# A change to a kernel

A Trainium2 kernel in Tile for eight cores. Each change is traced through the code before it is run; then its result is given, and at the end why.

## The inputs

From the reference program:

~~~python
kernel_name = 'mk_adj_preln_d1_adj_1024_ce7db2'
_drawn_inputs = setup_float32
def setup_float32(seed: int = 0):
    np.random.seed(seed)
    _w = jnp.asarray
    def _rec_inputs():
        import jax
        import jax.numpy as jnp
        _gk = jax.random.key(0)
        x = -0.0003929 + 0.9999 * jax.random.normal(jax.random.fold_in(_gk, 1), (32, 512, 1024), jnp.float32)
        _w = (1.0 + jnp.arange(512, dtype=jnp.float32)) ** -0.5
        _w = _w / _w.mean()
        _pij = jnp.clip(0.0078125 * _w[:, None] * _w[None, :], 0.0, 1.0)
        _a = jax.random.uniform(jax.random.fold_in(_gk, 2), (512, 512)) < _pij
        _a = jnp.logical_or(_a, jnp.swapaxes(_a, -1, -2))
        _a = jnp.logical_or(_a, jnp.eye(512, dtype=bool))
        _af = _a.astype(jnp.float32)
        _af = _af * jax.random.uniform(jax.random.fold_in(_gk, 3), (512, 512), jnp.float32, 0.05, 0.198159)
        adj = _af
        return x, adj
    x, adj = _rec_inputs()
    def _L0_gnn_setup():
        import jax, jax.numpy as jnp
        import numpy as np
        NEG_SLOPE = 0.01
        key = jax.random.key(0)
        k1, k2, k3, k4, k5 = jax.random.split(key, 5)
        B, C, N, O = (32, 512, 1024, 512)
        x = jax.random.normal(k1, (B, C, N), dtype=jnp.float32)
        wq = jax.random.normal(k2, (C,), dtype=jnp.float32) * (1.0 / np.sqrt(C))
        wk = jax.random.normal(k3, (C,), dtype=jnp.float32) * (1.0 / np.sqrt(C))
        wm = jax.random.normal(k4, (O, C), dtype=jnp.float32) * (1.0 / np.sqrt(C))
        bm = jax.random.normal(k5, (O,), dtype=jnp.float32) * 0.01
        return {'x': x, 'wq': wq, 'wk': wk, 'wm': wm, 'bm': bm}
    _L0_gnn_all = _L0_gnn_setup()
    _L0_gnn_in = {k: v for k, v in _L0_gnn_all.items() if k in ('wq', 'wk', 'bm', )}
    del _L0_gnn_all
    return {
        "x": x,
        "adj": adj,
        "L0_gnn_wq": _L0_gnn_in["wq"],
        "L0_gnn_wk": _L0_gnn_in["wk"],
        "L0_gnn_bm": _L0_gnn_in["bm"],
    }
def setup_float32(seed=0):
    import zlib
    import numpy as np
    out = dict(_drawn_inputs(seed))
    spreads = {}
    factors = {'L0_gnn_wq': 8.0, 'L0_gnn_wk': 8.0, 'L0_gnn_bm': 6.631}
    for name, (base, spread) in spreads.items():
        noise = np.random.default_rng([zlib.crc32(name.encode()), seed]).standard_normal(out[name].shape)
        drawn = base * np.exp(spread * noise) if base else spread * noise
        out[name] = jnp.asarray(drawn.astype(out[name].dtype))
    for name, factor in factors.items():
        out[name] = (out[name] * factor).astype(out[name].dtype)
    return out
def setup_inputs():
    return {k: jnp.asarray(v).astype(jnp.bfloat16) for k, v in setup_float32(0).items()}
~~~

## The kernel

This version passes the check below.

~~~python
from concourse import mybir, bass
from concourse.libnrt import CoreAddress, logical_to_physical_core_id, get_dma_mask_from_physical
from concourse.masks import make_identity
BF, F32 = mybir.dt.bfloat16, mybir.dt.float32
ALU = mybir.AluOpType
ACT = mybir.ActivationFunctionType
AX = mybir.AxisListType
ENG = mybir.EngineType
NB, CT, NT, OT, N = 4, 4, 8, 4, 1024
NSLOT = 3
SLOPE = 0.01
def input_shard_spec():
    return {"x": (("core_a", "core_b", "hbm"), None, None)}
def route(arm, r):
    me = arm.logical % 8
    phys = logical_to_physical_core_id(arm.logical - me + r, arm.node_id_4)
    at = CoreAddress.from_physical(phys)
    mask = get_dma_mask_from_physical(arm.pa.phys, phys)
    return dict(pid=at.pnc, routing_id=at.rid, dma_engine_mask=mask)
def lanes(arm, r):
    return bin(route(arm, r)["dma_engine_mask"]).count("1")
def kernel(tc, ins, outs):
    nc = tc.nc
    x, out = ins["x"], outs[0]
    with (
        tc.sbuf_pool(name="const", bufs=1) as cp,
        tc.sbuf_pool(name="data", bufs=2) as dp,
        tc.sbuf_pool(name="small", bufs=4) as sp,
        tc.psum_pool(name="pz", bufs=2) as pz,
        tc.psum_pool(name="py", bufs=2) as py,
        tc.psum_pool(name="pm", bufs=1) as pm,
    ):
        land = [[cp.tile([128, N], BF, name=f"land{s}_{t}") for t in range(NSLOT)] for s in range(7)]
        flat = [t[:] for s in land for t in s]
        with tc.collective(replica_groups=[list(range(8))], shared_outs=flat, sems=8 * NSLOT) as cc:
            with tc.manual_schedule(engines={ENG.PE, ENG.DVE, ENG.Activation, ENG.Pool}):
                body(tc, nc, ins, out, x, cp, dp, sp, pz, py, pm, land, flat, cc)
def body(tc, nc, ins, out, x, cp, dp, sp, pz, py, pm, land, flat, cc):
    V, S, P = nc.vector, nc.scalar, nc.tensor
    xs = [cp.tile([128, CT, N], BF, name=f"x{b}") for b in range(NB)]
    adj = cp.tile([128, OT, 512], BF, name="adj")
    rows = cp.tile([12, 128], BF, name="rows")
    def load0(c):
        nc.sync.dma_start(out=xs[0][:, c], in_=x[0, c * 128:(c + 1) * 128, :])
    def load_adj(h):
        nc.sync.dma_start(out=adj[:, 2 * h:2 * h + 2], in_=ins["adj"][h * 256:(h + 1) * 256, :].rearrange("(t p) c -> p t c", p=128))
    load0(0)
    for i, k in enumerate(("L0_gnn_wq", "L0_gnn_wk", "L0_gnn_bm")):
        nc.sync.dma_start(out=rows[i * 4:(i + 1) * 4, :], in_=ins[k][:].rearrange("(t p) -> t p", p=128))
    load0(1)
    load_adj(0)
    load0(2)
    load0(3)
    load_adj(1)
    for b in range(1, NB):
        nc.sync.dma_start(out=xs[b][:], in_=x[b].rearrange("(t p) n -> p t n", p=128))
    identf = cp.tile([128, 128], F32, name="identf")
    make_identity(nc, identf[:])
    ident = cp.tile([128, 128], BF, name="ident")
    ones = cp.tile([128, 128], BF, name="ones")
    mhalf = cp.tile([128, CT], F32, name="mhalf")
    warm = cp.tile([128, 1], F32, name="warm")
    V.memset(mhalf[:], -0.5)
    S.activation(warm[:], mhalf[:, 0:1], ACT.Exp)
    V.memset(ones[:], 1.0)
    H, Y, E, ST = {}, {}, {}, {}
    def stats(b, c):
        if b not in ST:
            ST[b] = {k: sp.tile([128, CT] + w, F32, name=k, bufs=2) for k, w in (("mv", [2]), ("ve", []), ("nm", []), ("rs", []), ("nmr", []))}
        st = sp.tile([128, 2, 6], F32, name="bnst")
        for i in range(2):
            V.bn_stats(out=st[:, i], in_=xs[b][:, c, i * 512:(i + 1) * 512])
        V.bn_aggr(out=ST[b]["mv"][:, c], in_=st[:])
    def hid_dve(b, c):
        if b not in H:
            H[b] = dp.tile([128, CT, N], BF, name="h")
        V.tensor_scalar(H[b][:, c], xs[b][:, c], ST[b]["rs"][:, c:c + 1], ST[b]["nmr"][:, c:c + 1], ALU.mult, ALU.add)
        V.tensor_scalar(H[b][:, c], H[b][:, c], 0.0, None, ALU.max)
    def rsq(b, c0, c1, fast=False):
        t, s, G = ST[b], slice(c0, c1), nc.gpsimd
        W = V if fast else G
        W.tensor_scalar(t["ve"][:, s], t["mv"][:, s, 1], 1e-5, None, ALU.add)
        W.tensor_scalar(t["nm"][:, s], t["mv"][:, s, 0], -1.0, None, ALU.mult)
        G.tensor_tensor(t["rs"][:, s], t["ve"][:, s], mhalf[:, s], ALU.pow)
        G.tensor_tensor(t["nmr"][:, s], t["nm"][:, s], t["rs"][:, s], ALU.mult)
    def hid(b, c):
        if b not in H:
            H[b] = dp.tile([128, CT, N], BF, name="h")
        S.activation(H[b][:, c], xs[b][:, c], ACT.Relu, bias=ST[b]["nmr"][:, c:c + 1], scale=ST[b]["rs"][:, c:c + 1])
    def qk(b):
        E[b] = {}
        ps = pm.tile([128, NT, 2], F32, name="misc")
        for n in range(NT):
            for c in range(CT):
                P.matmul(ps[:, n], H[b][:, c, n * 128:(n + 1) * 128], wqk[:, c], start=c == 0, stop=c == CT - 1)
        qk_fin(b, ps)
    def qk_fin(b, ps):
        t = sp.tile([128, NT, 2], F32, name="qksb", bufs=2)
        V.tensor_copy(out=t[:], in_=ps[:])
        m = sp.tile([128, 1], F32, name="qmp", bufs=2)
        V.tensor_reduce(out=m[:], in_=t[:, :, 0], axis=AX.X, op=ALU.max)
        E[b].update(qk=t, m=m)
    def qmax_pe(b):
        ps = pm.tile([128, 128], F32, name="misc")
        P.transpose(ps[:], E[b]["m"][:].to_broadcast([128, 128]), identf[:])
        E[b]["T"] = ps
    def qmax(b):
        e, t = E[b], E[b]["qk"]
        g = sp.tile([128, 1], F32, name="qmg", bufs=2)
        V.tensor_reduce(out=g[:], in_=e["T"][:], axis=AX.X, op=ALU.max)
        tm = sp.tile([128, NT], F32, name="tm", bufs=2)
        V.tensor_scalar(tm[:], t[:, :, 1], g[:], 0.0, ALU.add, ALU.max)
        nq = sp.tile([128, 2], F32, name="nq", bufs=2)
        V.tensor_scalar(nq[:, 0:1], g[:], -1.0, None, ALU.mult)
        V.tensor_scalar(nq[:, 1:2], g[:], -SLOPE, None, ALU.mult)
        d = sp.tile([128, NT], BF, name="dcol", bufs=2)
        S.activation(d[:], tm[:], ACT.Exp, scale=SLOPE - 1.0)
        e.update(nq=nq, d=d)
    def qexp(b):
        e, t = E[b], E[b]["qk"]
        a = sp.tile([128, NT], F32, name="acol", bufs=2)
        S.activation(a[:], t[:, :, 0], ACT.Exp, bias=e["nq"][:, 0:1])
        cc_ = sp.tile([128, NT], F32, name="ccol", bufs=2)
        S.activation(cc_[:], t[:, :, 0], ACT.Exp, bias=e["nq"][:, 1:2], scale=SLOPE)
        e.update(a=a, c=cc_)
    def bcast(b, col, name, fast=False):
        e = E[b]
        e[name] = dp.tile([128, N], BF, name=name)
        ps = pm.tile([128, NT, 128], BF, name="bc")
        for n in range(NT):
            P.transpose(ps[:, n], e[col][:, n:n + 1].to_broadcast([128, 128]), ident[:])
        if fast:
            V.tensor_copy(out=e[name][:], in_=ps[:].rearrange("p t m -> p (t m)"))
        else:
            S.copy(out=e[name][:], in_=ps[:].rearrange("p t m -> p (t m)"))
    def soft(b, n):
        e = E[b]
        e[n] = dp.tile([128, N], BF, name=f"e{n}")
        V.tensor_scalar(e[n][:], e["D"][:], e["c"][:, n:n + 1], e["a"][:, n:n + 1], ALU.mult, ALU.max)
    def psum_e(b, k):
        e = E[b]
        if k < 4:
            e["s", k] = dp.tile([128, N], BF, name=f"s{k}", bufs=1)
            V.tensor_tensor(e["s", k][:], e[2 * k][:], e[2 * k + 1][:], ALU.add)
        else:
            i, j = {4: (0, 1), 5: (2, 3), 6: (0, 2)}[k]
            V.tensor_tensor(e["s", i][:], e["s", i][:], e["s", j][:], ALU.add)
    def den(b, terms):
        ps = pm.tile([128, NT], F32, name="misc")
        for j in range(NT):
            for i, t in enumerate(terms):
                P.matmul(ps[:, j:j + 1], t[:, j * 128:(j + 1) * 128], ones[:, 0:1], start=i == 0, stop=i == len(terms) - 1)
        rf = sp.tile([128, NT], F32, name="rcolf", bufs=2)
        V.reciprocal(rf[:], ps[:])
        r = sp.tile([128, NT], BF, name="rcol", bufs=2)
        V.tensor_copy(out=r[:], in_=rf[:])
        E[b]["r"] = r
    def ypair(b, half, p, part=None):
        if p == 0 and part in (None, 0):
            Y[b, half] = dp.tile([128, NT, 256], BF, name=f"y{half}")
        if part in (None, 0):
            Y["ps"] = py.tile([128, 2, 256], F32, name="ypsum")
        ps = Y["ps"]
        for i in range(2) if part is None else [part]:
            n = 2 * p + i
            for c in range(CT):
                P.matmul(ps[:, i], H[b][:, c, n * 128:(n + 1) * 128], wT[:, c, half * 256:(half + 1) * 256],
                         start=c == 0, stop=c == CT - 1)
        if part in (None, 1):
            S.copy(out=Y[b, half][:, 2 * p:2 * p + 2], in_=ps[:])
    def main(b, o, hooks={}):
        z = pz.tile([128, N], F32, name="z")
        y = Y[b, o // 2]
        for n in range(NT):
            for f in hooks.get(n, ()):
                f()
            for i in range(2):
                s = slice(i * 512, (i + 1) * 512)
                P.matmul(z[:, s], y[:, n, (o % 2) * 128:(o % 2 + 1) * 128], E[b][n][:, s], start=n == 0, stop=n == NT - 1)
        return z
    def fin1(b, o, z):
        t = dp.tile([128, N], BF, name="t", bufs=4)
        V.tensor_tensor(t[:], z[:], E[b]["R"][:], ALU.mult)
        S.activation(t[:], t[:], ACT.Relu, bias=bm[:, o:o + 1])
        return t
    def fin3(b, o, t):
        V.tensor_tensor(t[:], t[:], xs[b][:, o], ALU.add)
    def ship(b, o, t):
        k = b * OT + o
        slot = k % NSLOT
        for arm in tc.SwitchCoreId([ENG.Pool, ENG.SP], n=128):
            me = arm.logical % 8
            if me:
                if k >= NSLOT:
                    cc.wait_inc(cc.sems[7 * NSLOT + slot], lanes_from0(arm, me), acquire_for_writing=[], block_collective=True)
                cc.remote_dma(land[me - 1][slot][:], t[:], remote_sem=cc.sems[(me - 1) * NSLOT + slot], **route(arm, 0))
                continue
            if k == 0:
                cc.wait_entry_barrier(synchronizes=flat)
            nc.sync.dma_start(out=out[b, o * 128:(o + 1) * 128, :], in_=t[:])
            for s in range(1, 8):
                buf = land[s - 1][slot]
                cc.wait_inc(cc.sems[(s - 1) * NSLOT + slot], lanes(arm, s), acquire=[buf[:]])
                nc.sync.dma_start(out=out[s * NB + b, o * 128:(o + 1) * 128, :], in_=buf[:])
            if k + NSLOT < NB * OT:
                for s in range(1, 8):
                    cc.remote_sem_update(cc.sems[7 * NSLOT + slot], release=[land[s - 1][slot][:]], **route(arm, s))
    def lanes_from0(arm, me):
        return lanes(arm, 0)
    wT = cp.tile([128, CT, 512], BF, name="wT")
    wqk = cp.tile([128, CT, 2], BF, name="wqk")
    bm = cp.tile([128, OT], F32, name="bm")
    def wtrans(h):
        ps = py.tile([128, CT, 256], BF, name="ypsum")
        for c in range(CT):
            for t in range(2):
                P.transpose(ps[:, c, t * 128:(t + 1) * 128], adj[:, 2 * h + t, c * 128:(c + 1) * 128], ident[:])
        S.copy(out=wT[:, :, h * 256:(h + 1) * 256], in_=ps[:])
    stats(0, 0)
    rsq(0, 0, 1)
    V.tensor_copy(out=ident[:], in_=identf[:])
    stats(0, 1)
    rsq(0, 1, 2)
    wtrans(0)
    ps = pm.tile([128, 12], BF, name="misc")
    P.transpose(ps[:], rows[:], ident[:12, :12])
    hid(0, 0)
    stats(0, 2)
    rsq(0, 2, 3)
    hid(0, 1)
    stats(0, 3)
    rsq(0, 3, 4, True)
    V.tensor_copy(out=wqk[:], in_=ps[:, 0:8].rearrange("p (j c) -> p c j", j=2))
    V.tensor_copy(out=bm[:], in_=ps[:, 8:12])
    hid(0, 2)
    hid_dve(0, 3)
    E[0] = {}
    psq = pm.tile([128, NT, 2], F32, name="misc")
    za = [pz.tile([128, 4, 256], F32, name="z") for _ in range(2)]
    def ya_c(c):
        for n in range(NT):
            P.matmul(za[n // 4][:, n % 4], H[0][:, c, n * 128:(n + 1) * 128], wT[:, c, 0:256], start=c == 0 and n % 2 == 0, stop=c == CT - 1 and n % 2 == 1)
    def qk_c(c):
        for n in range(NT):
            P.matmul(psq[:, n], H[0][:, c, n * 128:(n + 1) * 128], wqk[:, c], start=c == 0 and n == 0, stop=c == CT - 1 and n == NT - 1)
    ya_c(0)
    qk_c(0)
    ya_c(1)
    qk_c(1)
    qk_c(2)
    ya_c(2)
    qk_c(3)
    stats(1, 0)
    stats(1, 1)
    rsq(1, 0, 2)
    qk_fin(0, psq)
    wtrans(1)
    qmax_pe(0)
    ya_c(3)
    qmax(0)
    qexp(0)
    Y[0, 0] = dp.tile([128, NT, 256], BF, name="y0")
    ypair(0, 1, 0)
    for i in range(2):
        S.copy(out=Y[0, 0][:, 4 * i:4 * i + 2], in_=za[i][:, 0:2])
    bcast(0, "d", "D", True)
    for i in range(2):
        S.copy(out=Y[0, 0][:, 4 * i + 2:4 * i + 4], in_=za[i][:, 2:4])
    for n in range(NT):
        soft(0, n)
    ypair(0, 1, 1)
    ypair(0, 1, 2)
    ypair(0, 1, 3)
    hid(1, 0)
    hid(1, 1)
    stats(1, 2)
    stats(1, 3)
    rsq(1, 2, 4)
    for b in range(NB):
        nx, n2 = b + 1 < NB, b + 2 < NB
        if b == 0:
            z = main(b, 0, {6: [lambda: den(0, [E[0][n] for n in range(NT)])]})
            hid(1, 2)
            z1 = main(b, 1, {2: [lambda: bcast(0, "r", "R")]})
            stats(2, 0)
            stats(2, 1)
            t = fin1(b, 0, z)
            hid(1, 3)
            stats(2, 2)
            rsq(2, 0, 3)
            fin3(b, 0, t)
            ship(b, 0, t)
            stats(2, 3)
            rsq(2, 3, 4)
            t = fin1(b, 1, z1)
            z = main(b, 2, {2: [lambda: qk(1)], 5: [lambda: qmax_pe(1)]})
            qmax(1)
            qexp(1)
            fin3(b, 1, t)
            ship(b, 1, t)
            ypair(1, 0, 0)
            bcast(1, "d", "D")
            t = fin1(b, 2, z)
            ypair(1, 0, 1)
            soft(1, 0)
            soft(1, 1)
            fin3(b, 2, t)
            ship(b, 2, t)
            for n in range(2, 8):
                soft(1, n)
            z = main(b, 3)
            hid(2, 0)
            hid(2, 1)
            psum_e(1, 0)
            t = fin1(b, 3, z)
            ypair(1, 0, 2)
            hid(2, 2)
            ypair(1, 0, 3)
            hid(2, 3)
            fin3(b, 3, t)
            ship(b, 3, t)
            for k in range(1, 7):
                psum_e(1, k)
            continue
        if b == 1:
            ypair(b, 1, 0)
            ypair(b, 1, 1)
        den(b, [E[b]["s", 0]])
        hooks = {4: [lambda: bcast(b, "r", "R")]}
        if nx:
            hooks[2] = [lambda: qk(b + 1)]
            hooks[6] = [lambda: qmax_pe(b + 1), lambda: qmax(b + 1), lambda: qexp(b + 1)]
        z = main(b, 0, hooks)
        t = fin1(b, 0, z)
        if b > 1:
            ypair(b, 1, 0)
            ypair(b, 1, 1)
        if n2:
            stats(b + 2, 0)
            stats(b + 2, 1)
        fin3(b, 0, t)
        ship(b, 0, t)
        if n2:
            stats(b + 2, 2)
            stats(b + 2, 3)
            rsq(b + 2, 0, 4)
        z = main(b, 1, {3: [lambda: bcast(b + 1, "d", "D")]} if nx else {})
        if nx:
            soft(b + 1, 0)
            soft(b + 1, 1)
        t = fin1(b, 1, z)
        ypair(b, 1, 2)
        if nx:
            soft(b + 1, 2)
            soft(b + 1, 3)
        fin3(b, 1, t)
        ypair(b, 1, 3)
        ship(b, 1, t)
        z = main(b, 2)
        if nx:
            for n in range(4, 8):
                soft(b + 1, n)
        t = fin1(b, 2, z)
        if nx:
            ypair(b + 1, 0, 0)
            psum_e(b + 1, 0)
            psum_e(b + 1, 1)
        fin3(b, 2, t)
        if nx:
            ypair(b + 1, 0, 1)
            psum_e(b + 1, 2)
        if n2:
            for c in range(4):
                hid(b + 2, c)
        ship(b, 2, t)
        z = main(b, 3)
        if nx:
            for k in range(3, 7):
                psum_e(b + 1, k)
        t = fin1(b, 3, z)
        if nx:
            ypair(b + 1, 0, 2)
        fin3(b, 3, t)
        if nx:
            ypair(b + 1, 0, 3)
        ship(b, 3, t)
~~~

## The check

Each version is built for the chip and then run in the instruction-level simulator with its race detector on. The run must end, and the outputs must be finite and agree with the reference within bounds. A version can fail by a data race, a semaphore race, a deadlock, NaN or inf, wrong values, a read of memory that it has not written, or a refusal by the build. The simulator fills memory that was never written with NaN and refuses most reads of bytes that still belong to an earlier tile. Tile gives a tile its slot at its first write; tiles of one tag take their slots in the order in which the code first writes them, while other ready work may be reordered; a deadlock over slots is found when the kernel is built.

## Change 1, to the kernel above

~~~diff
--- before.py
+++ after.py
@@ -87,13 +87,15 @@
         if b not in H:
             H[b] = dp.tile([128, CT, N], BF, name="h")
         S.activation(H[b][:, c], xs[b][:, c], ACT.Relu, bias=ST[b]["nmr"][:, c:c + 1], scale=ST[b]["rs"][:, c:c + 1])
-    def qk(b):
+    def qk(b, later=False):
         E[b] = {}
         ps = pm.tile([128, NT, 2], F32, name="misc")
         for n in range(NT):
             for c in range(CT):
                 P.matmul(ps[:, n], H[b][:, c, n * 128:(n + 1) * 128], wqk[:, c], start=c == 0, stop=c == CT - 1)
-        qk_fin(b, ps)
+        E[b]["ps"] = ps
+        if not later:
+            qk_fin(b, ps)
     def qk_fin(b, ps):
         t = sp.tile([128, NT, 2], F32, name="qksb", bufs=2)
         V.tensor_copy(out=t[:], in_=ps[:])
@@ -198,7 +200,7 @@
             if k == 0:
                 cc.wait_entry_barrier(synchronizes=flat)
             nc.sync.dma_start(out=out[b, o * 128:(o + 1) * 128, :], in_=t[:])
-            for s in range(1, 8):
+            for s in (1, 3, 5, 4, 7, 2, 6):
                 buf = land[s - 1][slot]
                 cc.wait_inc(cc.sems[(s - 1) * NSLOT + slot], lanes(arm, s), acquire=[buf[:]])
                 nc.sync.dma_start(out=out[s * NB + b, o * 128:(o + 1) * 128, :], in_=buf[:])
@@ -274,52 +276,57 @@
     hid(1, 0)
     hid(1, 1)
     stats(1, 2)
-    stats(1, 3)
-    rsq(1, 2, 4)
+    rsq(1, 2, 3)
     for b in range(NB):
         nx, n2 = b + 1 < NB, b + 2 < NB
         if b == 0:
-            z = main(b, 0, {6: [lambda: den(0, [E[0][n] for n in range(NT)])]})
-            hid(1, 2)
-            z1 = main(b, 1, {2: [lambda: bcast(0, "r", "R")]})
+            z = main(b, 0, {3: [lambda: den(0, [E[0][n] for n in range(NT)])],
+                            7: [lambda: hid(1, 2), lambda: bcast(0, "r", "R")]})
+            stats(1, 3)
+            rsq(1, 3, 4)
             stats(2, 0)
-            stats(2, 1)
+            z1 = main(b, 1, {6: [lambda: qk(1, True)]})
             t = fin1(b, 0, z)
             hid(1, 3)
-            stats(2, 2)
-            rsq(2, 0, 3)
+            qk_fin(1, E[1]["ps"])
+            qmax_pe(1)
+            stats(2, 1)
+            rsq(2, 0, 2)
             fin3(b, 0, t)
             ship(b, 0, t)
+            qmax(1)
+            qexp(1)
+            stats(2, 2)
+            rsq(2, 2, 3)
+            t = fin1(b, 1, z1)
+            z = main(b, 2, {2: [lambda: bcast(1, "d", "D")]})
             stats(2, 3)
             rsq(2, 3, 4)
-            t = fin1(b, 1, z1)
-            z = main(b, 2, {2: [lambda: qk(1)], 5: [lambda: qmax_pe(1)]})
-            qmax(1)
-            qexp(1)
+            hid(2, 0)
             fin3(b, 1, t)
             ship(b, 1, t)
+            for n in range(4):
+                soft(1, n)
+            t = fin1(b, 2, z)
             ypair(1, 0, 0)
-            bcast(1, "d", "D")
-            t = fin1(b, 2, z)
             ypair(1, 0, 1)
-            soft(1, 0)
-            soft(1, 1)
+            for n in range(4, 8):
+                soft(1, n)
             fin3(b, 2, t)
             ship(b, 2, t)
-            for n in range(2, 8):
-                soft(1, n)
+            hid(2, 1)
+            hid(2, 2)
+            for k in range(3):
+                psum_e(1, k)
             z = main(b, 3)
-            hid(2, 0)
-            hid(2, 1)
-            psum_e(1, 0)
+            hid(2, 3)
             t = fin1(b, 3, z)
             ypair(1, 0, 2)
-            hid(2, 2)
             ypair(1, 0, 3)
-            hid(2, 3)
+            psum_e(1, 3)
             fin3(b, 3, t)
             ship(b, 3, t)
-            for k in range(1, 7):
+            for k in range(4, 7):
                 psum_e(1, k)
             continue
         if b == 1:
@@ -331,12 +338,13 @@
             hooks[2] = [lambda: qk(b + 1)]
             hooks[6] = [lambda: qmax_pe(b + 1), lambda: qmax(b + 1), lambda: qexp(b + 1)]
         z = main(b, 0, hooks)
+        if n2:
+            stats(b + 2, 0)
         t = fin1(b, 0, z)
         if b > 1:
             ypair(b, 1, 0)
             ypair(b, 1, 1)
         if n2:
-            stats(b + 2, 0)
             stats(b + 2, 1)
         fin3(b, 0, t)
         ship(b, 0, t)
@@ -347,14 +355,13 @@
         z = main(b, 1, {3: [lambda: bcast(b + 1, "d", "D")]} if nx else {})
         if nx:
             soft(b + 1, 0)
-            soft(b + 1, 1)
         t = fin1(b, 1, z)
         ypair(b, 1, 2)
-        if nx:
-            soft(b + 1, 2)
-            soft(b + 1, 3)
+        ypair(b, 1, 3)
+        if nx:
+            for n in range(1, 4):
+                soft(b + 1, n)
         fin3(b, 1, t)
-        ypair(b, 1, 3)
         ship(b, 1, t)
         z = main(b, 2)
         if nx:
~~~

### Trace

1. The diff, hunk by hunk.
 - `qk(b, later=False)`: stores the PSUM tile (tag `misc`, 1 buffer) in `E[b]["ps"]` and optionally leaves `qk_fin` to the caller.
 - `ship`: core 0 visits sources in the order `(1, 3, 5, 4, 7, 2, 6)`; touches `land` and `cc.sems`.
 - Before the loop: `stats(1, 3)` is removed and `rsq(1, 2, 4)` becomes `rsq(1, 2, 3)`.
 - b == 0 block: `den` moves to n=3, `hid(1, 2)` and `bcast(0,"r","R")` to n=7 of `main(0,0)`; `qk(1, True)` moves to n=6 of `main(0,1)`; `qk_fin`, `qmax_pe`, `qmax`, `qexp`, `bcast(1,"d","D")`, stats, `hid(2,*)`, `soft(1,*)` and `psum_e(1,*)` are rearranged. Tags: `misc`, `bc`, `z`, `h`, `e*`, `s*`, `mv` and its companions.
 - b ≥ 1: `stats(b+2, 0)` goes before `fin1`; `ypair(b,1,3)` and `soft(b+1,1..3)` move.

2. `ship`. The new tuple holds 1, 2, 3, 4, 5, 6 and 7 once each. Each trip uses `buf = land[s - 1][slot]` and semaphore `(s-1)*NSLOT + slot`, so buffer, semaphore and source still match. The credit loop stays `range(1, 8)`, after all seven stores are issued, with `release=[land[s - 1][slot][:]]`. For its landing slot, a sender at k waits only for core 0's credit for k-3, which comes after core 0 has received that source's k-3 tile; no sender waits directly on another sender's tile. The permutation adds no cycle.

3. Statistics of batch 1. `stats(1, 2)` then `rsq(1, 2, 3)` cover column 2; `hid(1, 2)` comes at n=7 of `main(0,0)`, later. `stats(1, 3)` and `rsq(1, 3, 4)` follow `main(0,0)`, and `hid(1, 3)` comes after them. Each hid reads written `rs` and `nmr` columns. Closed for the inputs of `hid`.

4. `den(0)` at n=3. It reads all eight `E[0][n]`; `for n in range(NT): soft(0, n)` stands before the loop. Its `misc` tile follows the `qmax_pe(0)` tile, whose last reader, the reduce in `qmax(0)`, is already issued. `bcast(0,"r","R")` at n=7 reads `E[0]["r"]`, set by `den` at n=3, and its `bc` slot was drained by the copy of `D`. `hid(1,2)` precedes the copy of `R` on ScalarE and needs only xs[1] and statistics. `fin1(0,0)` then finds R. No circular wait.

5. `qk(1, True)` at n=6 of `main(0,1)`. The call runs inside `main`, through `for f in hooks.get(n, ()): f()`, so its matmuls enter the trace before those of n=6. It reads `H[b][:, c, n * 128:(n + 1) * 128]` for c = 0, 1, 2, 3 with b = 1. Who has written those columns by then?
 - c=0: `hid(1, 0)` before the loop.
 - c=1: `hid(1, 1)` before the loop.
 - c=2: `hid(1, 2)`, hook 7 of `main(0,0)`, earlier.
 - c=3: `hid(1, 3)`, which stands after `z1 = main(b, 1, {6: [lambda: qk(1, True)]})` and after `t = fin1(b, 0, z)`.
 So the c=3 matmul is traced before its producer. Is there another writer of `H[1][:, 3]`? `hid_dve` is called only as `hid_dve(0, 3)`, and the setup issues only `hid(1, 0)` and `hid(1, 1)`. There is none.

6. Can the tracking turn the order round? Dependencies are taken from access history in the order of the code, and PE and Activation are in `manual_schedule`. At the n=6 trace point there is no earlier write of column 3, so the matmul gets no wait on `hid(1,3)`; instead, `hid(1,3)` as a later writer waits for the read. The matmul therefore reads before the write on every schedule. In the old text `hid(1, 3)` stood before `main(b, 2, {2: [lambda: qk(1)] ...})`, so the order really was inverted.

7. What lies in those bytes? `h` comes from `dp` with `bufs=2`. H[0] holds one slot, H[1] the other, and H[1] is the second tile of the tag, so no previous tile of it wrote there. Column 3 is bytes 6144 to 8191 of an 8192-byte row per partition. Its slot exists, since `hid(1, 0)` wrote first, but the column itself has never been written. The simulator fills it with NaN. For n=0, c=3, `stop=True`, the stationary operand is that column, and the product contaminates `ps[:, 0]`. The same occurs for n = 1 to 7. The Trainium skill's PSUM page says that a matmul without `first_mm` accumulates or overwrites by bit; neither case removes the bad operand.

8. Consequence beyond that read: `qk_fin(1, E[1]["ps"])` copies all eight `ps[:, n]`, takes the maximum, and `qexp(1)` and `qmax(1)` feed D, a and c of batch 1. No later instruction recomputes q and k for batch 1. `ypair(1, ...)` reads column 3 only after `hid(1, 3)`, so only the attention scores are hit.

9. Remaining places, b == 0. `misc`: den(0), then qk(1), `qk_fin` on DVE, `qmax_pe(1)`, `qmax(1)`, in producer then drain order. `z`: main(0,2) takes the slot freed by `fin1(b,0,z)`, and main(0,3) the one freed by `fin1(b,1,z1)`, both issued before. `bcast(1,"d","D")` at n=2 of `main(0,2)` reads `d` from `qmax(1)`, already issued. `hid(2, 0)` takes H[0]'s slot, last read by `ypair(0, 1, 3)`; `rsq(2, 0, 2)` covers column 0. `hid(2,1)` to `hid(2,3)` follow `rsq(2, 2, 3)` and `rsq(2, 3, 4)`.

10. Softmax pieces: `soft(1, 0..3)` and `soft(1, 4..7)` precede `psum_e(1, 0..2)`; k=3 then reads tiles 6 and 7; k = 4, 5, 6 follow. Every `s` is written before it is added. Closed.

11. b ≥ 1. `stats(b+2, 0)` reads only xs and still precedes `rsq(b + 2, 0, 4)`. `soft(b+1, 0)` and 1 to 3 follow the `D` broadcast at hook 3 of `main(b,1)`; 4 to 7 are unchanged. `ypair(b,1,3)` writes the last pair of `Y[b,1]` before `main(b, 2)` uses it. Closed.

12. Weighing. One fault stands, and it is certain on every schedule: `qk(1, True)` reads `H[1][:, 3]` ahead of `hid(1, 3)`, in a first-use slot. It is an ordered read of unwritten memory, not a race, because the later write waits for the read. The NaN in the scores is its next effect. The forecast is a failure by a read of memory never written, met in the `qk(1)` matmuls with c=3; NaN is the alternative name for the same event.

Verdict before the run: it reads memory that it has not written, or goes out of bounds (chance of passing: 3 in 100).

### Result

The version read memory that it had not written, or went out of bounds.

~~~text
concourse.bass_interp.WorkerFailure: Worker process crashed during simulation: 1 (exit code 1), 2 (exit code 1), 3 (exit code 1), 4 (exit code 1), 5 (exit code 1), 6 (exit code 1), 7 (exit code 1), 8 (exit code 1)
Worker 1 raised RuntimeError: Attempt to read data for sbuf tensor h_415 (id: 77) accessed memory that's uninitialized
(The other workers' errors are in this exception's `raised`, and on stderr.)
~~~

## Why change 1 failed

Another version passed the same check. Against the failing version:

~~~diff
--- before.py
+++ after.py
@@ -284,10 +284,10 @@
                             7: [lambda: hid(1, 2), lambda: bcast(0, "r", "R")]})
             stats(1, 3)
             rsq(1, 3, 4)
+            hid(1, 3)
             stats(2, 0)
             z1 = main(b, 1, {6: [lambda: qk(1, True)]})
             t = fin1(b, 0, z)
-            hid(1, 3)
             qk_fin(1, E[1]["ps"])
             qmax_pe(1)
             stats(2, 1)
~~~

The message reports a read of uninitialized bytes in a tensor named `h_415`, a tile of tag `h`; that it is batch 1's follows from the repair, which moves only `hid(1, 3)` and passes. Change 1 put `qk(1, True)` in hook 6 of `main(b, 1, ...)`. Its inner loop reads `H[b][:, c, n * 128:(n + 1) * 128]` for c = 0 to 3. Columns 0, 1 and 2 of `H[1]` are written earlier, by `hid(1, 0)`, `hid(1, 1)` and the hook holding `hid(1, 2)`. Column 3 has one writer, `hid(1, 3)`, and the failing version issues it only after that `main` call and `fin1(b, 0, z)`.

The deciding rule comes from the code and the Tile semantics: dependencies follow the order in which accesses are traced, so a write traced after the read cannot feed it. `H[1]` is the second `h` tile of a `bufs=2` tag, so no earlier `h` tile filled those bytes.

The added `hid(1, 3)`, after `rsq(1, 3, 4)` and before `z1 = main(...)`, removes the fault, and deleting the later line avoids a second write. This is a cure: the matmuls now depend on the activation.

On a chip (not run), the c=3 matmuls would take leftover SBUF bytes into q and k of batch 1, which nothing recomputes, so its attention would be wrong.

The trace in hindsight. The forecast was right. Step 5 decided it by listing the writer of each `H[1]` column and finding `hid(1, 3)` after `qk(1, True)`; step 6 closed the possibility of a wait, and step 7 the fresh slot, with its bytes 6144 to 8191 of 8192 correct for 4 × 1024 bf16. The result settles the doubt in step 12 between a refused read and NaN: the read itself was refused. The arguments in steps 2, 4 and 9 to 11 on the land order, slots and softmax pieces are consistent with the repaired version passing with those lines unchanged.

To carry over. When a change moves a matmul group that reads all slices of a tile into an earlier hook, list the writer of each slice and check that it is issued before the hook's trip, here all four `hid(1, c)`.
